# Self-attention scores on half-height row tiles, with paired score steps and a smaller key-spread buffer

A Trainium2 kernel in raw Bass, reviewed for correctness before it was run.

## The reference

~~~python
import numpy as np
import jax
import jax.numpy as jnp
def _softmax(x, axis=-1):
    return jax.nn.softmax(x, axis=axis)
def _gelu(x):
    return jax.nn.gelu(x, approximate=True)
def _silu(x):
    return jax.nn.silu(x)
def _sigmoid(x):
    return jax.nn.sigmoid(x)
def _layernorm(x, axis=-1, eps=1e-05):
    m = jnp.mean(x, axis=axis, keepdims=True)
    v = jnp.var(x, axis=axis, keepdims=True)
    return (x - m) / jnp.sqrt(v + eps)
def _scatter_add(tgt, idx, src, axis=0):
    return tgt.at[idx].add(src)
def _segment_sum(src, seg, n):
    return jax.ops.segment_sum(src, seg, n)
kernel_name = 'mk_decoder_postln_d1_seqx_r4_defcd9'
def setup_inputs(seed: int=0):
    np.random.seed(seed)
    _w = jnp.asarray
    def _rec_inputs():
        import jax
        import jax.numpy as jnp
        _rk = jax.random.key(seed)
        x = -0.0002928 + 1 * jax.random.normal(jax.random.fold_in(_rk, 1), (16, 100, 256), jnp.float32)
        _lenS = 100 - jax.random.randint(jax.random.fold_in(_rk, 7), (16,), 0, max(1, 100 // 4) + 1, jnp.int32)
        _lenS2 = 361 - jax.random.randint(jax.random.fold_in(_rk, 8), (16,), 0, max(1, 361 // 4) + 1, jnp.int32)
        _ctx_1024P = jax.random.normal(jax.random.fold_in(_rk, 11), (16, 16, 256), jnp.float32)
        _ctx_1024c = jax.random.dirichlet(jax.random.fold_in(_rk, 511), 0.3 * jnp.ones((16,), jnp.float32), (16, 361))
        _ctx_1024t = jnp.einsum('bsk,bkd->bsd', _ctx_1024c, _ctx_1024P)
        _ctx_1024t = _ctx_1024t * jax.lax.rsqrt(jnp.mean(jnp.square(_ctx_1024t)) + 1e-12) * 0.953939
        ctx_1024 = -1.39393e-06 + 0.999914 * (_ctx_1024t + 0.3 * jax.random.normal(jax.random.fold_in(_rk, 611), (16, 361, 256), jnp.float32))
        return (x, ctx_1024, _lenS2)
    x, ctx_1024, _lenS2 = _rec_inputs()
    def _L0_attn_setup():
        import jax, jax.numpy as jnp
        import numpy as np
        D_MODEL = 256
        N_HEADS = 16
        HEAD_DIM = D_MODEL // N_HEADS
        SCALE = HEAD_DIM ** (-0.5)
        def apply_rotary(x):
            seq_len = x.shape[-2]
            freqs = 10000.0 ** (jnp.arange(0, HEAD_DIM, 2.0, dtype=jnp.float32) / HEAD_DIM)
            t = jnp.arange(seq_len, dtype=jnp.float32)
            angles = t[:, None] * freqs[None, :]
            sin = jnp.sin(angles)[None, None]
            cos = jnp.cos(angles)[None, None]
            x1, x2 = (x[..., ::2], x[..., 1::2])
            return jnp.concatenate([x1 * cos - x2 * sin, x2 * cos + x1 * sin], axis=-1)
        key = jax.random.key(seed)
        ks = jax.random.split(key, 5)
        B, T = (2, 512)
        std = D_MODEL ** (-0.5)
        return {'x': jax.random.normal(ks[0], (B, T, D_MODEL), dtype=jnp.float32), 'qkv_w': jax.random.normal(ks[1], (D_MODEL, 3 * D_MODEL), dtype=jnp.float32) * std, 'qkv_b': jnp.zeros((3 * D_MODEL,), dtype=jnp.float32), 'out_w': jax.random.normal(ks[2], (D_MODEL, D_MODEL), dtype=jnp.float32) * std, 'out_b': jnp.zeros((D_MODEL,), dtype=jnp.float32)}
    _L0_attn_all = _L0_attn_setup()
    _L0_attn_in = {k: v for k, v in _L0_attn_all.items() if k in ('qkv_w', 'qkv_b', 'out_w', 'out_b')}
    del _L0_attn_all
    def _L0_xattn_setup():
        import jax, jax.numpy as jnp
        import numpy as np
        import math
        B, S, DM, H, DK, DV = (2, 512, 256, 16, 64, 64)
        NEG = -1000000.0
        key = jax.random.key(seed)
        ks = jax.random.split(key, 12)
        inp = {'queries': jax.random.normal(ks[0], (B, S, DM), jnp.float32), 'keys': jax.random.normal(ks[1], (B, S, DM), jnp.float32), 'values': jax.random.normal(ks[2], (B, S, DM), jnp.float32), 'WQ': jax.random.normal(ks[3], (H, DM, DK), jnp.float32) / math.sqrt(DM), 'bQ': jax.random.normal(ks[4], (H, DK), jnp.float32) * 0.02, 'WK': jax.random.normal(ks[5], (H, DM, DK), jnp.float32) / math.sqrt(DM), 'bK': jax.random.normal(ks[6], (H, DK), jnp.float32) * 0.02, 'WV': jax.random.normal(ks[7], (H, DM, DV), jnp.float32) / math.sqrt(DM), 'bV': jax.random.normal(ks[8], (H, DV), jnp.float32) * 0.02, 'WO': jax.random.normal(ks[9], (H * DV, DM), jnp.float32) / math.sqrt(H * DV), 'bO': jax.random.normal(ks[10], (DM,), jnp.float32) * 0.02, 'source_seq_len': jax.random.randint(ks[11], (B,), 1, S + 1).astype(jnp.int64)}
        return inp
    _L0_xattn_all = _L0_xattn_setup()
    _L0_xattn_in = {k: v for k, v in _L0_xattn_all.items() if k in ('WQ', 'bQ', 'WK', 'bK', 'WV', 'bV', 'WO', 'bO')}
    del _L0_xattn_all
    def _L0_ffn_setup():
        import jax, jax.numpy as jnp
        import numpy as np
        B, S, D, E, F = (2, 512, 256, 14, 512)
        key = jax.random.key(seed)
        k = jax.random.split(key, 4)
        h = jax.random.normal(k[0], (B, S, D), dtype=jnp.float32)
        router_w = jax.random.normal(k[1], (D, E), dtype=jnp.float32) * 0.02
        w1 = jax.random.uniform(k[2], (E, D, F), dtype=jnp.float32, minval=-1.0, maxval=1.0) * float(np.sqrt(6.0 / D))
        w2 = jax.random.uniform(k[3], (E, F, D), dtype=jnp.float32, minval=-1.0, maxval=1.0) * float(np.sqrt(6.0 / F))
        b1 = jnp.zeros((E, F), dtype=jnp.float32)
        b2 = jnp.zeros((E, D), dtype=jnp.float32)
        return {'h': h, 'router_w': router_w, 'w1': w1, 'b1': b1, 'w2': w2, 'b2': b2}
    _L0_ffn_all = _L0_ffn_setup()
    _L0_ffn_in = {k: v for k, v in _L0_ffn_all.items() if k in ('router_w', 'w1', 'b1', 'w2', 'b2')}
    del _L0_ffn_all
    return {'x': x, 'ctx_1024': ctx_1024, '_lenS2': _lenS2, 'L0_attn_qkv_w': _L0_attn_in['qkv_w'], 'L0_attn_qkv_b': _L0_attn_in['qkv_b'], 'L0_attn_out_w': _L0_attn_in['out_w'], 'L0_attn_out_b': _L0_attn_in['out_b'], 'L0_xattn_WQ': _L0_xattn_in['WQ'], 'L0_xattn_bQ': _L0_xattn_in['bQ'], 'L0_xattn_WK': _L0_xattn_in['WK'], 'L0_xattn_bK': _L0_xattn_in['bK'], 'L0_xattn_WV': _L0_xattn_in['WV'], 'L0_xattn_bV': _L0_xattn_in['bV'], 'L0_xattn_WO': _L0_xattn_in['WO'], 'L0_xattn_bO': _L0_xattn_in['bO'], 'L0_ffn_router_w': _L0_ffn_in['router_w'], 'L0_ffn_w1': _L0_ffn_in['w1'], 'L0_ffn_b1': _L0_ffn_in['b1'], 'L0_ffn_w2': _L0_ffn_in['w2'], 'L0_ffn_b2': _L0_ffn_in['b2']}
def reference(x, ctx_1024, _lenS2, L0_attn_qkv_w, L0_attn_qkv_b, L0_attn_out_w, L0_attn_out_b, L0_xattn_WQ, L0_xattn_bQ, L0_xattn_WK, L0_xattn_bK, L0_xattn_WV, L0_xattn_bV, L0_xattn_WO, L0_xattn_bO, L0_ffn_router_w, L0_ffn_w1, L0_ffn_b1, L0_ffn_w2, L0_ffn_b2):
    import jax
    import jax.numpy as jnp
    def _L0_attn_ref(x, qkv_w, qkv_b, out_w, out_b):
        import jax, jax.numpy as jnp
        import numpy as np
        D_MODEL = 256
        N_HEADS = 16
        HEAD_DIM = D_MODEL // N_HEADS
        SCALE = HEAD_DIM ** (-0.5)
        def apply_rotary(x):
            seq_len = x.shape[-2]
            freqs = 10000.0 ** (jnp.arange(0, HEAD_DIM, 2.0, dtype=jnp.float32) / HEAD_DIM)
            t = jnp.arange(seq_len, dtype=jnp.float32)
            angles = t[:, None] * freqs[None, :]
            sin = jnp.sin(angles)[None, None]
            cos = jnp.cos(angles)[None, None]
            x1, x2 = (x[..., ::2], x[..., 1::2])
            return jnp.concatenate([x1 * cos - x2 * sin, x2 * cos + x1 * sin], axis=-1)
        B, T, D = x.shape
        qkv = x @ qkv_w + qkv_b
        q, k, v = jnp.split(qkv, 3, axis=-1)
        def to_heads(a):
            return a.reshape(B, T, N_HEADS, HEAD_DIM).transpose(0, 2, 1, 3)
        q, k, v = (to_heads(q), to_heads(k), to_heads(v))
        q = apply_rotary(q)
        k = apply_rotary(k)
        scores = jnp.einsum('bhqd,bhkd->bhqk', q, k) * SCALE
        weights = jax.nn.softmax(scores, axis=-1)
        attn = jnp.einsum('bhqk,bhkd->bhqd', weights, v)
        attn = attn.transpose(0, 2, 1, 3).reshape(B, T, D)
        return attn @ out_w + out_b
    def _L0_xattn_ref(queries, keys, values, WQ, bQ, WK, bK, WV, bV, WO, bO, source_seq_len):
        import jax, jax.numpy as jnp
        import numpy as np
        import math
        B, S, DM, H, DK, DV = (2, 512, 256, 16, 64, 64)
        NEG = -1000000.0
        Bq, Sq, _ = queries.shape
        Sk = keys.shape[1]
        Q = jnp.einsum('bsd,hdk->bhsk', queries, WQ) + bQ[None, :, None, :]
        K = jnp.einsum('btd,hdk->bhtk', keys, WK) + bK[None, :, None, :]
        V = jnp.einsum('btd,hdv->bhtv', values, WV) + bV[None, :, None, :]
        scores = jnp.einsum('bhsk,bhtk->bhst', Q, K) / math.sqrt(Q.shape[-1])
        causal_ok = jnp.arange(Sk)[None, :] <= jnp.arange(Sq)[:, None]
        pad_ok = jnp.arange(Sk)[None, :] < source_seq_len[:, None]
        allowed = causal_ok[None, None, :, :] & pad_ok[:, None, None, :]
        attn = jax.nn.softmax(jnp.where(allowed, scores, NEG), axis=-1)
        heads = jnp.einsum('bhst,bhtv->bhsv', attn, V)
        concat = heads.transpose(0, 2, 1, 3).reshape(Bq, Sq, -1)
        return concat @ WO + bO
    def _L0_ffn_ref(h, router_w, w1, b1, w2, b2):
        import jax, jax.numpy as jnp
        import numpy as np
        B, S, D, E, F = (2, 512, 256, 14, 512)
        Bb, Ss, Dd = h.shape
        x = h.reshape(-1, Dd)
        logits = x @ router_w
        assignments = jnp.argmax(logits, axis=-1)
        probs = jax.nn.softmax(logits, axis=-1)
        weights = jnp.take_along_axis(probs, assignments[:, None], axis=1)[:, 0]
        hid = jnp.einsum('nd,edf->nef', x, w1) + b1
        hid = jax.nn.gelu(hid, approximate=False)
        all_out = jnp.einsum('nef,efd->ned', hid, w2) + b2
        sel = jnp.take_along_axis(all_out, assignments[:, None, None], axis=1)[:, 0, :]
        moe_out = (sel * weights[:, None]).reshape(Bb, Ss, Dd)
        return moe_out
    x = _layernorm(x + _L0_attn_ref(x, L0_attn_qkv_w, L0_attn_qkv_b, L0_attn_out_w, L0_attn_out_b), axis=-1)
    x = _layernorm(x + _L0_xattn_ref(x, ctx_1024, ctx_1024, L0_xattn_WQ, L0_xattn_bQ, L0_xattn_WK, L0_xattn_bK, L0_xattn_WV, L0_xattn_bV, L0_xattn_WO, L0_xattn_bO, _lenS2), axis=-1)
    x = _layernorm(x + _L0_ffn_ref(x, L0_ffn_router_w, L0_ffn_w1, L0_ffn_b1, L0_ffn_w2, L0_ffn_b2), axis=-1)
    return x
_drawn_inputs = setup_inputs
def setup_inputs(seed=0):
    import zlib
    import numpy as np
    out = dict(_drawn_inputs(seed))
    spreads = {'L0_attn_qkv_b': (0.0, 0.1),
     'L0_attn_out_b': (0.0, 0.1),
     'L0_ffn_b1': (0.0, 0.669),
     'L0_ffn_b2': (0.0, 0.668)}
    factors = {'L0_xattn_bQ': 5.932, 'L0_xattn_bK': 8.0}
    for name, (base, spread) in spreads.items():
        noise = np.random.default_rng([zlib.crc32(name.encode()), seed]).standard_normal(out[name].shape)
        drawn = base * np.exp(spread * noise) if base else spread * noise
        out[name] = jnp.asarray(drawn.astype(out[name].dtype))
    for name, factor in factors.items():
        out[name] = (out[name] * factor).astype(out[name].dtype)
    return out
~~~

## The kernel before

This version passed the check below.

Parts that the change does not touch are left out, as marked.

~~~python
from contextlib import ExitStack
import numpy as np
import concourse.bass as bass
from concourse import mybir
F32 = mybir.dt.float32
F32R = mybir.dt.float32r
BF16 = mybir.dt.bfloat16
I32 = mybir.dt.int32
ALU = mybir.AluOpType
ACT = mybir.ActivationFunctionType
AX_X = mybir.AxisListType.X
B, T, D = 16, 100, 256
TK = 361
H = 16
HD = D // H
DK = 64
DC = H * DK
NE, F = 14, 512
P = 128
KC = D // P
GB = 4
NG = B // GB
GT = GB * T
UH = 4
UW = UH * T
UB = H // UH
NU = GB * UB
PAIRS = DC // P
EB = 6
MORE = (B * T - 1) // P
ET = -(-(NE + MORE) // EB)
SLOTS = 3
NEG = -1.0e6
EPS = 1e-5
OUT_OF_RANGE = 4096
class Signal:
# ... lines 37 to 40 left out
    def value(self, turn, name):
        return turn * self.count + self.place[name]
    def at(self, turn, name):
        return self.sem, self.value(turn, name)
    def end(self, turn):
        return self.sem, turn * self.count + self.count
    def mark(self, instruction, name):
        assert name in self.place, name
        instruction.then_inc(self.sem, 1)
class Banked:
    def __init__(self, sem, name, plan, first, bank_of):
        self.of_step = {}
        for own, kinds in (("self", OWN), ("rest", [k for k in PROJECTIONS if k not in OWN])):
            for p in range(2):
                steps = [s for s in plan if s[0] in kinds and bank_of[s] == p]
                steps = [s for s in first if s in steps] + [s for s in steps if s not in first]
                signal = Signal(sem(f"{name}_{own}{p}"), steps)
                for step in steps:
                    self.of_step[step] = signal
    def at(self, turn, step):
        return self.of_step[step].at(turn, step)
    def mark(self, instruction, step):
        self.of_step[step].mark(instruction, step)
    def ends(self, it, first):
        out = []
        for signal in dict.fromkeys(self.of_step.values()):
            ahead = [s for s in first if s in signal.place]
            out.append(signal.at(it + 1, ahead[-1]) if ahead else signal.end(it))
        return out
FIRST = [("xT", 0), ("qk", 0), ("rotary", 0), ("v", 0), ("qkT", 0), ("xT", 1)]
COPIED_BY_VECTOR = {9, 10, 12, 15, 16, 17, 18, 19, 20, 21, 28}
PLAN = [
    ('scores', 0), ('qk', 1), ('sums', 0),
    ('scores', 1),
    ('scores', 2), ('v', 1), ('turn', 0), ('rotary', 1), ('xT', 2), ('qkT', 1), ('sums', 1),
    ('scores', 3), ('cT', 0), ('sums', 2), ('sums', 3), ('pv', 0), ('qk', 2), ('turn', 1),
    ('scores', 4), ('rotary', 2), ('pv', 1), ('sums', 4), ('pv_out', 0), ('cT', 1), ('turn', 2),
    ('scores', 5), ('pv', 2), ('sums', 5), ('turn', 3),
    ('scores', 6), ('cT', 2), ('qkT', 2), ('pv_out', 1), ('pv', 3), ('turn', 4), ('sums', 6), ('v', 2),
    ('scores', 7), ('sums', 7), ('xT', 3), ('pv', 4), ('turn', 5),
    ('scores', 8), ('out', 0), ('qk', 3), ('sums', 8), ('cT', 3), ('pv', 5), ('turn', 6),
    ('scores', 9), ('K', 0), ('pv', 6), ('rotary', 3), ('turn', 7),
    ('scores', 10), ('sums', 9), ('qkT', 3), ('norm1', 0), ('turn', 8), ('pv_out', 2), ('sums', 10), ('pv_out', 3),
    ('K', 1),
    ('scores', 11), ('pv', 7), ('v', 3), ('turn', 9),
    ('scores', 12), ('out', 1), ('sums', 11), ('pv', 8), ('pv', 9), ('yT', 0), ('K', 2), ('norm1', 1), ('turn', 10),
    ('scores', 13), ('sums', 12), ('pv', 10), ('turn', 11), ('sums', 13), ('pv_out', 4), ('yT', 1), ('K', 3),
    ('scores', 14), ('pv', 11), ('turn', 12), ('pv_out', 5), ('K', 4), ('sums', 14),
    ('scores', 15), ('pv', 12), ('turn', 13), ('sums', 15), ('out', 2), ('V', 0, 0), ('turn', 14), ('norm1', 2),
    ('pv', 13), ('pv_out', 6), ('V', 0, 1), ('yT', 2), ('turn', 15), ('pv', 14), ('pv_out', 7), ('K', 5), ('pv', 15),
    ('V', 1, 0), ('out', 3), ('K', 6), ('norm1', 3), ('V', 1, 1), ('yT', 3), ('K', 7), ('Q', 0), ('Q', 1), ('Q', 2),
    ('Q', 3),
    ('scores', 16), ('Q', 4), ('Q', 5),
    ('scores', 17), ('Q', 6), ('sums', 16), ('Q', 7), ('sums', 17),
    ('scores', 18), ('turn', 16),
    ('scores', 19), ('sums', 18), ('turn', 17),
    ('scores', 20), ('pv', 16), ('sums', 19), ('turn', 18), ('pv_out', 8), ('pv', 17),
    ('scores', 21), ('turn', 19), ('sums', 20),
    ('scores', 22), ('sums', 21), ('pv', 18), ('V', 2, 0), ('pv_out', 9), ('sums', 22), ('pv', 19), ('turn', 20),
    ('scores', 23), ('turn', 21), ('sums', 23),
    ('scores', 24), ('wo', 0), ('sums', 24), ('pv', 20), ('norm2', 0), ('pv_out', 10), ('turn', 22),
    ('scores', 25), ('pv', 21), ('V', 2, 1), ('turn', 23),
    ('scores', 26), ('pv', 22), ('rT', 0), ('sums', 25), ('turn', 24), ('pv', 23), ('sums', 26),
    ('scores', 27), ('pv_out', 11), ('V', 3, 0), ('V', 3, 1),
    ('scores', 28), ('turn', 25), ('sums', 27), ('wo', 1), ('turn', 26), ('pv', 24), ('logits', 0), ('pv_out', 12),
    ('sums', 28), ('pv', 25),
    ('scores', 29), ('turn', 27),
    ('scores', 30), ('norm2', 1), ('pv', 26), ('sums', 29), ('pv', 27), ('turn', 28), ('pv_out', 13), ('sums', 30),
    ('scores', 31), ('pv', 28), ('sums', 31), ('turn', 29), ('rT', 1), ('wo', 2), ('turn', 30), ('pv_out', 14),
    ('xT', 0), ('pv', 29), ('turn', 31), ('norm2', 2), ('pv', 30), ('qk', 0), ('pv_out', 15), ('pv', 31),
    ('logits', 1), ('rotary', 0), ('rT', 2), ('wo', 3), ('v', 0), ('norm2', 3), ('logits', 2), ('qkT', 0), ('rT', 3),
    ('xT', 1), ('logits', 3),
]
def attention_plan(splits=()):
    steps = []
    for step in PLAN:
        steps.append(step)
        if step[0] == "sums" and step[1] + 1 in splits:
            steps.append(("split", EARLY_PIECES + splits.index(step[1] + 1)))
    return steps
PROJECTIONS = ("xT", "qk", "v", "qkT", "cT", "K", "out", "yT", "V", "Q", "wo", "rT", "logits")
OWN = ("xT", "qk", "v", "qkT")
EARLY_PIECES = 3
SPLIT_STEPS = (3, 4, 6, 7, 8, 11, 12, 13)
PIECES = {"qk": 2, "v": 2, "out": 3, "K": 5, "V": 7, "Q": 9, "wo": 11}
SPLIT = ("xT", "cT", "yT")
def post_ln_decoder(nc, x, ctx, lens, qkv_w, qkv_b, out_w, out_b, WQ, bQ, WK, bK, WV, bV, WO, bO,
                    router_w, w1, b1, w2, b2, out):
    freqs = np.power(np.float32(10000.0), np.arange(0, HD, 2, dtype=np.float32) / np.float32(HD)).astype(np.float32)
    angles = (np.arange(T, dtype=np.float32)[:, None] * freqs[None, :]).astype(np.float32)
    cos, sin = np.cos(angles).astype(np.float32), np.sin(angles).astype(np.float32)
    rotary_table = np.concatenate([cos, cos, -sin, sin], axis=1)
    later = (np.arange(T)[None, :] > np.arange(T)[:, None]).astype(np.float32)
    own_head = HD ** -0.5 * (np.arange(P)[:, None] // HD == np.arange(P // HD)[None, :]).astype(np.float32)
    def const(name, a):
        return nc.inline_tensor(np.ascontiguousarray(a, np.float32), name=name).ap()
    c_ident = const("c_ident", np.eye(P))
    c_rotary = const("c_rotary", rotary_table)
    c_later = const("c_later", later)
    c_iota = const("c_iota", np.tile(np.arange(P), (P, 1)))
    c_own = const("c_own", own_head)
    c_before = const("c_before", np.triu(np.ones((T, T)), 1))
    c_experts_before = const("c_experts_before", np.tile(np.triu(np.ones((NE, NE)), 1).T.reshape(1, -1), (P, 1)))
    c_token = const("c_token", np.tile(np.arange(T)[:, None], (1, 1)))
    c_batch = const("c_batch", np.tile(np.arange(B)[None, :], (T, 1)))
    c_filled = const("c_filled", np.tile(P * (1 + np.arange(MORE))[None, :], (P, 1)))
    ctx_mean = nc.dram_tensor("ctx_mean", [B, T, D], F32, kind="Internal").ap()
    rows = nc.dram_tensor("token_rows", [B * T, D], F32, kind="Internal").ap()
    plan, first = attention_plan(), FIRST
    first_turn_plan = attention_plan(splits=SPLIT_STEPS)
    last_turn_plan = [step for step in plan if step not in first]
    bank_of = {s: k % 2 for k, s in enumerate([s for s in plan if s[0] in PROJECTIONS])}
    bank_order = [[s for s in bank_of if bank_of[s] == p] for p in range(2)]
    top = ExitStack()
    with top:
        def sem(name):
            return top.enter_context(nc.semaphore(name))
        def psum(name, dt=F32):
            return top.enter_context(nc.psum_tensor(name, [P, 512], dt))
        def sb(name, shape, dt=F32, stack=top):
            return stack.enter_context(nc.sbuf_tensor(name, shape, dt))
        bank = [psum(f"bank{k}") for k in range(8)]
        ident = sb("ident", [P, P])
        iota = sb("iota", [P, P])
        half_power = sb("half_power", [P, 1])
        logits_all = sb("logits_all", [T, B, NE])
        att = ExitStack()
        with att:
            def ab(name, shape, dt=F32):
                return sb(name, shape, dt, att)
            Wqkv = [ab(f"Wqkv_{p}", [P, KC, 3 * D], F32R) for p in "hl"]
            Wout = [ab(f"Wout_{p}", [P, KC, D], F32R) for p in "hl"]
            WQs = [ab(f"WQ_{p}", [P, KC, DC], F32R) for p in "hl"]
            WKs = [ab(f"WK_{p}", [P, KC, DC], F32R) for p in "hl"]
            WVs = [ab(f"WV_{p}", [P, KC, DC], F32R) for p in "hl"]
            WOs = [ab(f"WO_{p}", [P, PAIRS, D], F32R) for p in "hl"]
            Wr = ab("Wr", [P, KC, NE])
            qkv_bias = ab("qkv_bias", [T, 3 * D])
            out_bias = ab("out_bias", [T, D])
            v_bias = ab("v_bias", [T, DC])
            o_bias = ab("o_bias", [T, D])
            q_bias = ab("q_bias", [P, PAIRS])
            q_bias_scaled = ab("q_bias_scaled", [P, PAIRS])
            k_bias = ab("k_bias", [P, PAIRS])
            rotary = ab("rotary", [T, 4 * (HD // 2)])
            later_sb = ab("later_sb", [T, T])
            own = ab("own", [P, P // HD])
            ident_neg = ab("ident_neg", [T, T], BF16)
            len_i = ab("len_i", [T, B], I32)
            len_f = ab("len_f", [T, B])
            mask_b = ab("mask_b", [T, GB, T], BF16)
            xs = ab("xs", [T, GB, D])
            cy = ab("cy", [T, GB, D])
            xT = [ab(f"xT_{p}", [P, KC, T], F32R) for p in "hl"]
            cT = [ab(f"cT_{p}", [P, KC, GT], F32R) for p in "hl"]
            yT = [ab(f"yT_{p}", [P, KC, GT], F32R) for p in "hl"]
            qk = ab("qk", [T, 2 * D])
            rot = ab("rot", [T, 2 * D])
            rot_b = ab("rot_b", [T, 2 * D])
            rT = ab("rT", [P, KC, T])
            qkT = ab("qkT", [P, 2, 2 * KC, T])
            kD = ab("kD", [P, 2, KC, P // HD, T])
            vS = ab("vS", [T, 2, H, 2 * HD])
            probs = ab("probs", [T, SLOTS, UW])
            probsT = ab("probsT", [T, 2, UW])
            neg_max = ab("neg_max", [T, SLOTS, UH])
            row_sum = ab("row_sum", [T, SLOTS, UH])
            row_inv = ab("row_inv", [T, SLOTS, UH])
            oS = [ab(f"oS_{p}", [P, KC, T], F32R) for p in "hl"]
            oX = [ab(f"oX_{p}", [P, PAIRS, T], F32R) for p in "hl"]
            qX = ab("qX", [P, PAIRS, GT])
            kX = ab("kX", [P, GB, PAIRS, 2, T])
            vX = ab("vX", [T, 2, DC])
            y1 = ab("y1", [T, GB, D])
            added = ab("added", [T, D])
            stats = ab("stats", [T, 6])
            waiter = ab("waiter", [1, 1])
            fixed_mark = ab("fixed_mark", [1, 1])
            mean_var = ab("mean_var", [T, 2])
            var_eps = ab("var_eps", [T, 1])
            rstd = ab("rstd", [T, 1])
            keys_flat = kX[:, :, :, :, :].rearrange("p j m h t -> p (j m h t)")
            fix_a, fix_b = keys_flat[:, 0:D], keys_flat[:, D:2 * D]
            len_row = ab("len_row", [1, B], I32)
            sc_bank, pt_bank, pv_bank, pj_bank = bank[0:2], bank[2:4], bank[4:6], bank[6:8]
            def spread_keys(j, c):
                keys = qkT[:, j % 2, KC + c, :].unsqueeze(1).broadcast_to([P, P // HD, T])
                return kD[:, j % 2, c, :, :], keys, own[:, :].unsqueeze(2).broadcast_to([P, P // HD, T])
            small_in = sem("small_in")
            late_in = sem("late_in")
            lens_in = sem("lens_in")
            raw_in = [sem(f"raw_in{k}") for k in range(3)]
            weights_hi = sem("weights_hi")
            weights_lo = sem("weights_lo")
            set_up = sem("set_up")
            late_set = sem("late_set")
            ctx_fixed = sem("ctx_fixed")
            fix_dma = [sem(f"fix_dma{b}") for b in range(B)]
            fix_step = [sem(f"fix_step{b}") for b in range(B)]
            x_in = sem("x_in")
            c_in = sem("c_in")
            y_stored = sem("y_stored")
            units = list(range(2 * NU))
            jobs = list(range(NU))
            scores_ready = Signal(sem("scores_ready"), units)
            max_ready = Signal(sem("max_ready"), units)
            exp_ready = Signal(sem("exp_ready"), units)
            inv_ready = Signal(sem("inv_ready"), units)
            probs_ready = Signal(sem("probs_ready"), units)
            turned = Signal(sem("turned"), units)
            probsT_ready = Signal(sem("probsT_ready"), units)
            pv_done = Signal(sem("pv_done"), units)
            o_high = Signal(sem("o_high"), jobs)
            o_low = Signal(sem("o_low"), jobs)
            pj_ready = Banked(sem, "ready", plan, first, bank_of)
            pj_taken = Banked(sem, "taken", plan, first, bank_of)
            part_high = {k: Signal(sem(f"{k}_high"), [(k, j) for j in range(GB)]) for k in SPLIT}
            rot_steps = Signal(sem("rot_steps"), [(j, k) for j in range(GB) for k in range(2)])
            keys_ready = [Signal(sem(f"keys_ready{c}"), list(range(GB))) for c in range(KC)]
            x_biased = Signal(sem("x_biased"), list(range(GB)))
            y1_biased = Signal(sem("y1_biased"), list(range(GB)))
            ln_names = [s for s in plan if s[0] in ("out", "wo")]
            ln_stats = Signal(sem("ln_stats"), ln_names)
            ln_mean = Signal(sem("ln_mean"), ln_names)
# ... lines 265 to 268 left out
            BEFORE_LOOP, LAST = -1, NG - 1
            def first_turn(it):
                return isinstance(it, int) and it <= 0
            first_of_kind = [("qk", 0), ("v", 0), ("out", 0), ("K", 0), ("V", 0, 0), ("Q", 0), ("wo", 0)]
            def before_loop(it):
                return isinstance(it, int) and it == BEFORE_LOOP
            def last_turn(it):
                return isinstance(it, int) and it == LAST
            def turn_of(step, it):
                return it + 1 if step in first else it
            block = att.enter_context(nc.Block())
            def pieces():
                out = []
                def add(parts, cut, source):
                    out.append((cut(parts[0]), cut(parts[1]), source))
                for c in range(KC):
                    add(Wqkv, lambda t: t[:, c, :], [qkv_w[c * P:(c + 1) * P, :]])
# ... lines 286 to 289 left out
                for c in range(2):
                    m = slice(c * PAIRS // 2, (c + 1) * PAIRS // 2)
                    add(WOs, lambda t: t[:, m, :].rearrange("p c w -> p (c w)"), [WO.rearrange("(m p) n -> p m n", p=P)[:, m, :]])
                return out
            weight_pieces = pieces()
            slots = qX[:, :, :].rearrange("p m t -> p (m t)")[:, 0:3 * DC].rearrange("p (s w) -> p s w", s=3)
            def raw(k):
                return slots[:, k % 3, 0:weight_pieces[k][0].shape[1]]
            def raw_there(k):
                return raw_in[k % 3], 16 * (k // 3 + 1)
            N_SMALL = 5 * 16
            N_LATE = 7 * 16
            @block.sync
            def _(sp):
                def load_piece(k):
# ... lines 305 to 310 left out
                    sp.dma_start(target, source).then_inc(raw_in[k % 3], 16)
                bc = lambda ap, n, w: ap.rearrange("(o n) -> o n", o=1).broadcast_to([n, w])
                sp.dma_start(len_row[:, :], lens.rearrange("(o n) -> o n", o=1)).then_inc(lens_in, 16)
                sp.dma_start(len_i[:, :], bc(lens, T, B)).then_inc(lens_in, 16)
# ... lines 315 to 318 left out
                for dst, src in (
                    (rotary[:, :], c_rotary), (own[:, :], c_own),
                    (qkv_bias[:, :], bc(qkv_b, T, 3 * D)), (out_bias[:, :], bc(out_b, T, D)),
                ):
                    sp.dma_start(dst, src).then_inc(small_in, 16)
                load_piece(EARLY_PIECES - 1)
                for dst, src in (
                    (later_sb[:, :], c_later), (iota[:, :], c_iota),
                    (v_bias[:, :], bV.rearrange("(o h) k -> o (h k)", o=1).broadcast_to([T, DC])),
                    (o_bias[:, :], bc(bO, T, D)),
                    (k_bias[:, :], bK.rearrange("(m two) k -> (two k) m", two=2)),
# ... lines 330 to 358 left out
            def _(pool):
# ... lines 360 to 386 left out
                def do(step, it):
                    g = turn_of(step, it)
                    kind, n = step[0], step[1]
                    if first_turn(it) and step == ("cT", 0):
                        pool.wait_ge(late_in, N_LATE)
                    if kind == "rotary":
# ... lines 393 to 408 left out
                    elif kind == "yT":
                            pool.wait_ge(*pj_ready.at(g, ("yT", n)))
                            y1_biased.mark(pool.tensor_tensor(y1[:, n, :], y1[:, n, :], o_bias[:, :], ALU.add), n)
                def turn(steps, it):
                    for step in steps:
                        do(step, it)
# ... lines 415 to 421 left out
            def _(act):
# ... lines 423 to 429 left out
                def do(step, it):
# ... lines 431 to 496 left out
                    elif kind == "rT":
                        act.wait_ge(*pj_ready.at(g, step))
                        pj_taken.mark(act.copy(rT[:, :, :], ps[:, 0:KC * T].rearrange("p (c t) -> p c t", c=KC)), step)
                def turn(steps, it):
                    for step in steps:
                        do(step, it)
# ... lines 503 to 511 left out
            def _(dve):
# ... lines 513 to 532 left out
                def do(step, it):
# ... lines 534 to 560 left out
                    elif kind == "rotary":
# ... lines 562 to 569 left out
                        if n:
                            dve.wait_ge(*pj_ready.at(g, ("qkT", n - 1)))
                        for s in range(2):
                            dve.tensor_tensor(out4[:, :, s, :], pairs[:, :, s, :], table(0), ALU.mult)
# ... lines 574 to 591 left out
                    elif kind == "scores":
                        s = n % SLOTS
                        src = sc_bank[n % 2][0:T, 0:UW].rearrange("p (h k) -> p h k", h=UH)
                        dve.wait_ge(*scores_ready.at(g, n))
                        max_ready.mark(dve.tensor_reduce(neg_max[:, s, :], src, AX_X, ALU.max, negate=True), n)
                    elif kind == "sums":
                        s = n % SLOTS
                        dve.wait_ge(*exp_ready.at(g, n))
                        inv_ready.mark(dve.reciprocal(row_inv[:, s, :], row_sum[:, s, :]), n)
                    elif kind == "turn" and n in COPIED_BY_VECTOR:
                        dve.wait_ge(*turned.at(g, n))
                        if n >= 2:
                            dve.wait_ge(*pv_done.at(g, n - 2))
                        probsT_ready.mark(dve.tensor_copy(probsT[:, n % 2, :], pt_bank[n % 2][0:T, 0:UW]), n)
                    elif kind == "pv_out":
                        dve.wait_ge(*o_high.at(g, n))
                        if n < NU // 2:
                            i = dve.tensor_tensor(oS[1][:, n % 2, :], pv_bank[n % 2][:, 0:T], oS[0][:, n % 2, :].bitcast(F32), ALU.subtract)
                        else:
                            m4 = ((n - NU // 2) % 2) * 4
                            i = dve.tensor_tensor(oX[1][:, m4:m4 + 4, :], pv_bank[n % 2][:, 0:4 * T].rearrange("p (c t) -> p c t", c=4),
                                                  oX[0][:, m4:m4 + 4, :].bitcast(F32), ALU.subtract)
                        o_low.mark(i, n)
                    elif kind == "V":
                        half = step[2]
                        dve.wait_ge(*pj_ready.at(g, step))
                        if n >= 2:
                            dve.wait_ge(*pv_done.at(g, NU + UB * (n - 1) - 1))
                        w = slice(half * 512, (half + 1) * 512)
                        pj_taken.mark(dve.tensor_tensor(vX[:, n % 2, w], ps[0:T, :], v_bias[:, w], ALU.add), step)
                    elif kind == "out":
# ... lines 623 to 633 left out
                    elif kind == "logits":
                        dve.wait_ge(*pj_ready.at(g, step))
                        i = dve.tensor_copy(logits_all[:, bass.ds(g * GB + n, 1), :].rearrange("p o e -> p (o e)"), ps[0:T, 0:NE])
                        pj_taken.mark(i, step)
                def turn(steps, it):
                    for step in steps:
                        do(step, it)
                    for last in pj_ready.ends(it, () if last_turn(it) else first):
                        dve.wait_ge(*last)
                    dve.wait_ge(*probs_ready.end(it))
# ... lines 644 to 646 left out
                with dve.Fori(1, NG - 1) as it:
                    turn(plan, it)
                turn(last_turn_plan, LAST)
            @block.tensor
            def _(pe):
                pe.wait_ge(small_in, N_SMALL)
                pe.wait_ge(set_up, 2)
                def taken(turn, steps, but=None):
                    last = {}
                    for step in sorted(steps, key=lambda s: pj_taken.of_step[s].place[s]):
                        last[pj_taken.of_step[step]] = step
                    for signal, step in last.items():
                        if signal is not but:
                            pe.wait_ge(*signal.at(turn, step))
                def three(ps, lefts, rights):
                    pairs = [(0, 0), (0, 1), (1, 0)]
                    n = len(lefts[0])
                    for k in range(n):
                        for q, (a, b) in enumerate(pairs):
                            i = pe.matmul(ps, lefts[a][k], rights[b][k], start=(k == 0 and q == 0),
                                          stop=(k == n - 1 and q == 2))
                    return i
                def do(step, it):
                    g = turn_of(step, it)
                    kind, n = step[0], step[1]
                    if first_turn(it) and step == ("scores", NU):
                        pe.wait_ge(late_in, N_LATE)
                        pe.wait_ge(late_set, 4)
                    if first_turn(it) and step in first_of_kind:
                        pe.wait_ge(weights_lo, PIECES[kind])
                    if kind in PROJECTIONS:
                        p = bank_of[step]
                        ps = pj_bank[p]
                        bank_before = [s for s in bank_order[p][:bank_order[p].index(step)] if (s in first or not before_loop(it)) and not (s in first and last_turn(it))]
                        own_signal = None
                        if bank_before:
                            own_signal = pj_taken.of_step[bank_before[-1]]
# ... lines 684 to 688 left out
                    if kind in ("xT", "cT", "yT", "rT"):
# ... lines 690 to 695 left out
                        elif kind == "yT":
                            pe.wait_ge(*ln_done.at(g, ("out", n)))
                            src = y1[:, n, :]
                        else:
                            pe.wait_ge(*ln_done.at(g, ("wo", n)))
                            src = cy[:, n, :]
# ... lines 702 to 704 left out
                    elif kind in ("qk", "v"):
                        lo, hi = (0, 2 * D) if kind == "qk" else (2 * D, 3 * D)
                        i = three(ps[0:T, 0:hi - lo], [[t[:, c, :] for c in range(KC)] for t in xT],
                                  [[t[:, c, lo:hi] for c in range(KC)] for t in Wqkv])
                        pj_ready.mark(i, step)
                    elif kind == "qkT":
                        pe.wait_ge(*rot_steps.at(g, (n, 1)))
                        for c in range(2 * KC):
                            i = pe.transpose(ps[:, c * T:(c + 1) * T], rot[:, c * P:(c + 1) * P], ident[0:T, 0:T])
                        pj_ready.mark(i, step)
                    elif kind in ("K", "Q"):
                        if kind == "K":
                            W, rhs = WKs, cT
                        else:
                            W, rhs = WQs, yT
                        i = three(ps[:, 0:GT], [[t[:, c, n * P:(n + 1) * P] for c in range(KC)] for t in W],
                                  [[t[:, c, :] for c in range(KC)] for t in rhs])
                        pj_ready.mark(i, step)
                    elif kind == "V":
                        w = slice(step[2] * 512, (step[2] + 1) * 512)
                        i = three(ps[0:T, :], [[t[:, c, n * T:(n + 1) * T] for c in range(KC)] for t in cT],
                                  [[t[:, c, w] for c in range(KC)] for t in WVs])
                        pj_ready.mark(i, step)
                    elif kind == "out":
                        pe.wait_ge(*o_low.at(g, 2 * n + 1))
                        i = three(ps[0:T, 0:D], [[t[:, c, :] for c in range(KC)] for t in oS],
                                  [[t[:, c, :] for c in range(KC)] for t in Wout])
                        pj_ready.mark(i, step)
                    elif kind == "wo":
                        pe.wait_ge(*o_low.at(g, NU // 2 + 2 * n + 1))
                        i = three(ps[0:T, 0:D], [[t[:, m, :] for m in range(PAIRS)] for t in oX],
                                  [[t[:, m, :] for m in range(PAIRS)] for t in WOs])
                        pj_ready.mark(i, step)
                    elif kind == "logits":
                        for c in range(KC):
                            i = pe.matmul(ps[0:T, 0:NE], rT[:, c, :], Wr[:, c, :], start=(c == 0), stop=(c == KC - 1))
                        pj_ready.mark(i, step)
                    elif kind == "scores":
                        ps = sc_bank[n % 2]
                        if n >= 2:
                            pe.wait_ge(*exp_ready.at(g, n - 2))
                        if n < NU:
                            j, c = n // UB, n % UB
                            if c % 2 == 0:
                                pe.wait_ge(*keys_ready[c // 2].at(g, j))
                            i = pe.matmul(ps[0:T, 0:UW], qkT[:, j % 2, c // 2, :],
                                          kD[:, j % 2, c // 2, (c % 2) * UH:(c % 2 + 1) * UH, :].rearrange("p h t -> p (h t)"),
                                          start=True, stop=True)
                        else:
                            j, c = (n - NU) // UB, n % UB
                            if j == 0:
                                taken(g, [("Q", 2 * c), ("Q", 2 * c + 1), ("K", 2 * c), ("K", 2 * c + 1)])
                            pe.wait_ge(*mask_ready.at(g, j))
                            pe.matmul(ps[0:T, 0:UW].rearrange("p (h t) -> p h t", h=UH), ident_neg[:, :],
                                      mask_b[:, j, :].unsqueeze(1).broadcast_to([T, UH, T]), start=True, stop=False, skip_group_check=True)
                            for q in range(2):
                                m = 2 * c + q
                                i = pe.matmul(ps[0:T, q * 2 * T:(q + 1) * 2 * T], qX[:, m, j * T:(j + 1) * T],
                                              kX[:, j, m, :, :].rearrange("p h t -> p (h t)"), start=False, stop=(q == 1), skip_group_check=True)
                        scores_ready.mark(i, n)
                    elif kind == "turn":
                        pe.wait_ge(*probs_ready.at(g, n))
                        if n >= 2:
                            pe.wait_ge(*probsT_ready.at(g, n - 2))
                        for h in range(UH):
                            i = pe.transpose(pt_bank[n % 2][0:T, h * T:(h + 1) * T], probs[:, n % SLOTS, h * T:(h + 1) * T], ident[0:T, 0:T])
                        turned.mark(i, n)
                    elif kind == "pv":
                        job = n // 2
                        ps = pv_bank[job % 2]
                        pe.wait_ge(*probsT_ready.at(g, n))
                        if job >= 2 and n % 2 == 0:
                            pe.wait_ge(*o_low.at(g, job - 2))
                        for h in range(UH):
                            pt = probsT[:, n % 2, h * T:(h + 1) * T]
                            if n < NU:
                                j = n // UB
                                head = (n % UB) * UH + h
                                if h == 0:
                                    taken(g, [("v", j)])
                                r = 32 * ((head // 2) % 4)
                                i = pe.matmul(ps[r:r + 32, 0:T], vS[:, j % 2, head, :], pt, start=(head % 2 == 0), stop=(head % 2 == 1), skip_group_check=True)
                            else:
                                j = (n - NU) // UB
                                head = (n % UB) * UH + h
                                if h == 0:
                                    taken(g, [("V", j, head * DK // 512)])
# ... lines 792 to 794 left out
                        pv_done.mark(i, n)
                def turn(steps, it):
                    for step in steps:
                        do(step, it)
                    for last in pj_taken.ends(it, () if last_turn(it) else first):
                        pe.wait_ge(*last)
                for step in first:
                    do(step, BEFORE_LOOP)
                turn(first_turn_plan, 0)
                with pe.Fori(1, NG - 1) as it:
                    turn(plan, it)
                turn(last_turn_plan, LAST)
        experts_block(nc, top, sem, sb, bank, ident, iota, half_power, logits_all, rows,
                      c_before, c_experts_before, c_token, c_batch, c_filled, w1, b1, w2, b2, out)
def experts_block(nc, top, sem, sb, bank, ident, iota, half_power, logits_all, rows,
                  c_before, c_experts_before, c_token, c_batch, c_filled, w1, b1, w2, b2, out):
    NX = EB * (ET + 1)
    FT = F // P
    EARLY_WEIGHTS = 3
    EARLY = 2
# ... lines 815 to 921 left out
    RANKS = slice(0, B * NE)
    block = top.enter_context(nc.Block())
    @block.sync
    def _(sp):
# ... lines 926 to 934 left out
        for k in range(EARLY_WEIGHTS):
            load_first(k)
        sp.dma_start(b2r[:, :, :], b2.rearrange("(o e) d -> o e d", o=1).broadcast_to([P, NE, D])).then_inc(b2_in, 16)
        sp.wait_ge(rows_asked, 1)
        for k in range(EARLY_WEIGHTS, EB):
# ... lines 940 to 1036 left out
    def _(pool):
# ... lines 1038 to 1057 left out
        with pool.Fori(0, ET) as g:
            used = pool.value_load(turn_used[0:1, bass.ds(g, 1)])
            with pool.If(used > 0):
                for k in range(EB):
# ... lines 1062 to 1069 left out
                    pool.indirect_dma_start(out=out.rearrange("b t d -> (b t) d"), out_offset=bass.IndirectOffsetOnAxis(ap=store_x[k][:, :], axis=0),
                                            in_=res[k][:, :], in_offset=None, bounds_check=B * T - 1, oob_is_err=False).then_inc(out_stored[k], 16)
                    pool.wait_ge(*y_summed.at(g, k))
                    gather(k, g * EB + (EB + k), load_x_ready.sem, load_x_ready.value(g, k))
    @block.vector
    def _(dve):
# ... lines 1076 to 1118 left out
        link(dve.tensor_tensor(blk_f[:, :], away[:, :], expert_own[:, :], ALU.add))
        dve.tensor_tensor(at_blk[:, :, 0, :], iota[0:T, 0:NX].unsqueeze(1).broadcast_to([T, B, NX]), wide(blk_f[:, :], T, NX), ALU.is_equal).then_inc(blocks_marked, 1)
        dve.tensor_tensor(at_row[:, :, :], iota[0:T, :].unsqueeze(1).broadcast_to([T, B, P]), wide(row_f[:, :], T, P), ALU.is_equal)
        dve.wait_ge(blocks_marked, 1)
# ... lines 1123 to 1130 left out
        dve.tensor_copy(expert_i[:, 0:NE], iota[:, 0:NE])
        dve.tensor_scalar(expert_i[:, NE:NX], expert_f[:, :], float(NE - 1), None, ALU.min).then_inc(expert_ready, 1)
        dve.tensor_scalar(turn_used[:, :], iota[:, 0:ET], float(EB), n_used[:, :], ALU.mult, ALU.is_lt).then_inc(expert_ready, 1)
        dve.wait_ge(inverted, 1)
# ... lines 1135 to 1168 left out
_INS = ["x", "ctx_1024", "_lenS2", "L0_attn_qkv_w", "L0_attn_qkv_b", "L0_attn_out_w", "L0_attn_out_b",
        "L0_xattn_WQ", "L0_xattn_bQ", "L0_xattn_WK", "L0_xattn_bK", "L0_xattn_WV", "L0_xattn_bV",
        "L0_xattn_WO", "L0_xattn_bO", "L0_ffn_router_w", "L0_ffn_w1", "L0_ffn_b1", "L0_ffn_w2", "L0_ffn_b2"]
_OUTS = [((B, T, D), "float32")]
def kernel(**inputs):
# ... lines 1174 to 1179 left out
    for name in _INS:
        a = _np.ascontiguousarray(inputs[name])
        arrays[f"in_{name}_dram"] = a
        args.append(nc.dram_tensor(f"in_{name}_dram", a.shape, _mybir.dt.from_np(a.dtype), kind="ExternalInput").ap())
    for i, (shape, dtype) in enumerate(_OUTS):
        dt = _mybir.dt.from_np(_np.dtype(dtype))
        args.append(nc.dram_tensor(f"out_{i}_dram", shape, dt, kind="ExternalOutput").ap())
# ... lines 1187 to 1191 left out
~~~

## The change

The self-attention score matmul of a unit contracts over all 128 partitions, although its four heads occupy only 64 of them. The change contracts each unit over its own 64 rows, so the even and odd units of a chunk sit in different row groups of the PE array and can overlap. The helper `paired` puts the two score steps of each pair next to each other in the shared plan. Spread keys then need four head columns rather than eight, which halves `kD`, shrinks `own` and halves the elementwise work of building them.

~~~diff
--- before.py
+++ after.py
@@ -110,11 +110,20 @@
     ('xT', 0), ('pv', 29), ('turn', 31), ('norm2', 2), ('pv', 30), ('qk', 0), ('pv_out', 15), ('pv', 31),
     ('logits', 1), ('rotary', 0), ('rT', 2), ('wo', 3), ('v', 0), ('norm2', 3), ('logits', 2), ('qkT', 0), ('rT', 3),
     ('xT', 1), ('logits', 3),
 ]
+def paired(plan):
+    steps = []
+    for step in plan:
+        if step[0] == "scores" and step[1] < NU:
+            if step[1] % 2:
+                steps += [("scores", step[1] - 1), step]
+        else:
+            steps.append(step)
+    return steps
 def attention_plan(splits=()):
     steps = []
-    for step in PLAN:
+    for step in paired(PLAN):
         steps.append(step)
         if step[0] == "sums" and step[1] + 1 in splits:
             steps.append(("split", EARLY_PIECES + splits.index(step[1] + 1)))
     return steps
@@ -130,9 +139,9 @@
     angles = (np.arange(T, dtype=np.float32)[:, None] * freqs[None, :]).astype(np.float32)
     cos, sin = np.cos(angles).astype(np.float32), np.sin(angles).astype(np.float32)
     rotary_table = np.concatenate([cos, cos, -sin, sin], axis=1)
     later = (np.arange(T)[None, :] > np.arange(T)[:, None]).astype(np.float32)
-    own_head = HD ** -0.5 * (np.arange(P)[:, None] // HD == np.arange(P // HD)[None, :]).astype(np.float32)
+    own_head = HD ** -0.5 * (np.arange(P)[:, None] % (P // 2) // HD == np.arange(UH)[None, :]).astype(np.float32)
     def const(name, a):
         return nc.inline_tensor(np.ascontiguousarray(a, np.float32), name=name).ap()
     c_ident = const("c_ident", np.eye(P))
     c_rotary = const("c_rotary", rotary_table)
@@ -183,9 +192,9 @@
             q_bias_scaled = ab("q_bias_scaled", [P, PAIRS])
             k_bias = ab("k_bias", [P, PAIRS])
             rotary = ab("rotary", [T, 4 * (HD // 2)])
             later_sb = ab("later_sb", [T, T])
-            own = ab("own", [P, P // HD])
+            own = ab("own", [P, UH])
             ident_neg = ab("ident_neg", [T, T], BF16)
             len_i = ab("len_i", [T, B], I32)
             len_f = ab("len_f", [T, B])
             mask_b = ab("mask_b", [T, GB, T], BF16)
@@ -198,9 +207,9 @@
             rot = ab("rot", [T, 2 * D])
             rot_b = ab("rot_b", [T, 2 * D])
             rT = ab("rT", [P, KC, T])
             qkT = ab("qkT", [P, 2, 2 * KC, T])
-            kD = ab("kD", [P, 2, KC, P // HD, T])
+            kD = ab("kD", [P, 2, KC, UH, T])
             vS = ab("vS", [T, 2, H, 2 * HD])
             probs = ab("probs", [T, SLOTS, UW])
             probsT = ab("probsT", [T, 2, UW])
             neg_max = ab("neg_max", [T, SLOTS, UH])
@@ -223,10 +232,10 @@
             fix_a, fix_b = keys_flat[:, 0:D], keys_flat[:, D:2 * D]
             len_row = ab("len_row", [1, B], I32)
             sc_bank, pt_bank, pv_bank, pj_bank = bank[0:2], bank[2:4], bank[4:6], bank[6:8]
             def spread_keys(j, c):
-                keys = qkT[:, j % 2, KC + c, :].unsqueeze(1).broadcast_to([P, P // HD, T])
-                return kD[:, j % 2, c, :, :], keys, own[:, :].unsqueeze(2).broadcast_to([P, P // HD, T])
+                keys = qkT[:, j % 2, KC + c, :].unsqueeze(1).broadcast_to([P, UH, T])
+                return kD[:, j % 2, c, :, :], keys, own[:, :].unsqueeze(2).broadcast_to([P, UH, T])
             small_in = sem("small_in")
             late_in = sem("late_in")
             lens_in = sem("lens_in")
             raw_in = [sem(f"raw_in{k}") for k in range(3)]
@@ -746,10 +755,11 @@
                         if n < NU:
                             j, c = n // UB, n % UB
                             if c % 2 == 0:
                                 pe.wait_ge(*keys_ready[c // 2].at(g, j))
-                            i = pe.matmul(ps[0:T, 0:UW], qkT[:, j % 2, c // 2, :],
-                                          kD[:, j % 2, c // 2, (c % 2) * UH:(c % 2 + 1) * UH, :].rearrange("p h t -> p (h t)"),
+                            rows_of = slice((c % 2) * (P // 2), (c % 2 + 1) * (P // 2))
+                            i = pe.matmul(ps[0:T, 0:UW], qkT[rows_of, j % 2, c // 2, :],
+                                          kD[rows_of, j % 2, c // 2, :, :].rearrange("p h t -> p (h t)"),
                                           start=True, stop=True)
                         else:
                             j, c = (n - NU) // UB, n % UB
                             if j == 0:
~~~

## The check

The check is the build for the chip, then a run in the instruction-level simulator with its race detector on. The run must end, and the outputs must be finite and agree with the reference within bounds. The ways it can end:

A. it passes
B. a data race: two accesses to the same memory (SBUF, PSUM or DRAM) that nothing orders, a PSUM bank conflict among them
C. a semaphore race: a wait that different increments can meet, or an increment or clear that is not ordered with a wait and can change what the wait sees
D. deadlock or hang: instructions wait on each other for ever, whether the build finds the cycle, the simulator stops, or the run times out
E. NaN or inf turns up in an output or on the way
F. wrong values: finite, but they differ from the reference by more than the check allows
G. a read of memory that was never written or still holds another tile's data, or an access out of bounds
H. the build refuses the kernel: no space, an operand or instruction that the hardware rules do not allow, or a check of the builder such as low-precision accumulation
I. the chip stops the program with an error

## The review, before the run

**Layout and values.** The new mask is `np.arange(P)[:, None] % (P // 2) // HD == np.arange(UH)[None, :]`. Rows 0–63 give heads 0–3 of the chunk, and rows 64–127 give heads 4–7 in the same four columns. Unit `c` reads `rows_of` 0:64 or 64:128 of chunk `c // 2`, which holds heads 4c to 4c+3. Every product that was dropped had a zero factor, so the arithmetic is unchanged.

**Shapes.** `own`, `c_own`, `kD` and both broadcasts in `spread_keys` all use `UH` = 4. The right operand is `[64, 400]` and the left is `[64, 100]`. The output fits one bank. SBUF use falls.

**Row tiles.** Both operands start at partition 0 or 64, which are legal row positions. The two units write `sc_bank[0]` and `sc_bank[1]`, so the two row tiles never share a PSUM bank. Each is a single `start=True, stop=True` group.

**Keys.** The wait on `keys_ready[c // 2]` is made only for even `c`. The even unit directly precedes the odd one on PE, so the wait covers both.

**Projection banks.** `bank_of` looks only at `PROJECTIONS` steps, whose relative order `paired` keeps. The `pj_ready` and `pj_taken` counts therefore stand. The per-unit `Signal` counts, `scores_ready` to `pv_done`, come from `units` and do not depend on plan order.

**Order of steps within each engine.** This is the place that deserves the least trust. `paired` drops an even score step where it stood and emits it in front of the odd one, so even scores move later. All other steps stay put, including the `sums` step that consumes the even unit. The plan opens with:

`('scores', 0), ('qk', 1), ('sums', 0), ('scores', 1)`

After pairing it reads `qk 1, sums 0, scores 0, scores 1`. The vector engine walks this list in order.

- At `sums 0` it runs `dve.wait_ge(*exp_ready.at(g, n))`, with g = 0 and n = 0. `end` equals a full count per turn, so the wait is for the first increment.
- `exp_ready` for unit 0 comes from the exponential on the scalar engine. That code is not shown, but the exponential must use `neg_max` and wait for `max_ready` of unit 0.
- `max_ready` of unit 0 is marked only in the vector engine's own `scores` branch, by `max_ready.mark(dve.tensor_reduce(neg_max...` . That instruction now sits behind the wait.

So the vector engine waits on the scalar engine, which waits on an instruction queued behind the vector engine's own wait. No other engine marks `max_ready`. PE can still issue scores 0 and 1, but it then stalls at `turn 0`, which needs `probs_ready` of unit 0.

The same inversion occurs wherever `sums n` for even n stands before `scores n+1`. Reading `PLAN`, that holds for n = 0, 4, 6, 8, 10 and 14. Units 2 and 12 escape, because their `sums` come after scores 3 and 13. Odd units are safe because their score steps do not move. Cross-attention units 16–31 are not paired.

The first inversion is in turn 0, right after the `first` steps. Both `plan` and `first_turn_plan` pass through `paired`, so no turn avoids it. The extra `split` steps hang on `sums` and do not alter that opening.

**Could something else fail first?** Until that point the changed writes are the narrower `own` load and the narrower `kD` build, the latter ordered by the unchanged `keys_ready`. The two early score matmuls go to separate banks. No new race, uninitialised read or illegal operand appears before the stall.

**Repair.** Emit both score steps at the even unit's place, or move each even `sums` behind its pair and recheck the waits that follow.

Chances: A 3%, B 1%, C 1%, D 91%, E 0%, F 1%, G 1%, H 2%, I 0%.

Forecast: D.

## The result

The version deadlocked.

~~~text
DeadlockException: Deadlock detected!
simulate(): machine quiescent with 34 timeline(s) still parked — deadlock:
  core 0 I-1100: parked on DeviceAcquire { device: Engine { engine: Activation, component: WAIT_STAGE }, role: OTHER, parts: DeviceParts { mask: 65535, mode: 0 } }
  core 0 I-1100: parked on SemWait { wait: SyncWait { sync_type: semaphore, id: 147, ant_name: Some("max_ready"), wait_mode: sem_ge_imm, wait_value: Some(1), wait_reg: None }, receive_overhead_ns: 8 }
  core 0 I-1101: parked on DeviceAcquire { device: Engine { engine: Activation, component: WAIT_STAGE }, role: OTHER, parts: DeviceParts { mask: 65535, mode: 0 } }
  core 0 I-1102: parked on DeviceAcquire { device: Engine { engine: Activation, component: WAIT_STAGE }, role: OTHER, parts: DeviceParts { mask: 65535, mode: 0 } }
  core 0 I-1103: parked on DeviceAcquire { device: Engine { engine: Activation, component: WAIT_STAGE }, role: OTHER, parts: DeviceParts { mask: 65535, mode: 0 } }
  core 0 I-1105: parked on DeviceAcquire { device: Engine { engine: Activation, component: WAIT_STAGE }, role: OTHER, parts: DeviceParts { mask: 65535, mode: 0 } }
  core 0 I-1106: parked on DeviceAcquire { device: Engine { engine: Activation, component: WAIT_STAGE }, role: OTHER, parts: DeviceParts { mask: 65535, mode: 0 } }
  core 0 I-1107: parked on DeviceAcquire { device: Engine { engine: Activation, component: ISSUE_QUEUE }, role: OTHER, parts: DeviceParts { mask: 65535, mode: 0 } }
  core 0 I-1107: parked on DeviceAcquire { device: Engine { engine: Activation, component: SEQ }, role: OTHER, parts: DeviceParts { mask: 65535, mode: 0 } }
  core 0 I-110: parked on SemWait { wait: SyncWait { sync_type: semaphore, id: 107, ant_name: Some("weights_lo"), wait_mode: sem_ge_imm, wait_value: Some(4), wait_reg: None }, receive_overhead_ns: 0 }
  core 0 I-2476: parked on SemWait { wait: SyncWait { sync_type: semaphore, id: 148, ant_name: Some("exp_ready"), wait_mode: sem_ge_imm, wait_value: Some(1), wait_reg: None }, receive_overhead_ns: 7 }
  core 0 I-2478: parked on DeviceAcquire { device: Engine { engine: DVE, component: WAIT_STAGE }, role: OTHER, parts: DeviceParts { mask: 65535, mode: 0 } }
  core 0 I-2480: parked on DeviceAcquire { device: Engine { engine: DVE, component: WAIT_STAGE }, role: OTHER, parts: DeviceParts { mask: 65535, mode: 0 } }
  core 0 I-2482: parked on DeviceAcquire { device: Engine { engine: DVE, component: WAIT_STAGE }, role: OTHER, parts: DeviceParts { mask: 65535, mode: 0 } }
[cut]
~~~

## The repair

A later version passed the same check. Against the failing version:

~~~diff
--- before.py
+++ after.py
@@ -109,20 +109,20 @@
     ('scores', 31), ('pv', 28), ('sums', 31), ('turn', 29), ('rT', 1), ('wo', 2), ('turn', 30), ('pv_out', 14),
     ('xT', 0), ('pv', 29), ('turn', 31), ('norm2', 2), ('pv', 30), ('qk', 0), ('pv_out', 15), ('pv', 31),
     ('logits', 1), ('rotary', 0), ('rT', 2), ('wo', 3), ('v', 0), ('norm2', 3), ('logits', 2), ('qkT', 0), ('rT', 3),
     ('xT', 1), ('logits', 3),
 ]
 def paired(plan):
     steps = []
     for step in plan:
         if step[0] == "scores" and step[1] < NU:
-            if step[1] % 2:
-                steps += [("scores", step[1] - 1), step]
+            if step[1] % 2 == 0:
+                steps += [step, ("scores", step[1] + 1)]
         else:
             steps.append(step)
     return steps
 def attention_plan(splits=()):
     steps = []
     for step in paired(PLAN):
         steps.append(step)
         if step[0] == "sums" and step[1] + 1 in splits:
             steps.append(("split", EARLY_PIECES + splits.index(step[1] + 1)))
~~~

## Why

**The fault.** It is in the helper `paired`:

`if step[1] % 2:`
`    steps += [("scores", step[1] - 1), step]`

An even score step is dropped where it stood and emitted only in front of the odd one. Every even self-attention score step therefore moves later in the plan. The `sums` steps that consume it do not move.

`PLAN` opens with `('scores', 0), ('qk', 1), ('sums', 0), ('scores', 1)`. After `paired` the order is qk 1, sums 0, scores 0, scores 1. `attention_plan` builds both `plan` and `first_turn_plan` from this list, so turn 0 already has the inverted order.

**The cycle, in code order on the vector engine.**

- First comes the waiter, sums 0: `dve.wait_ge(*exp_ready.at(g, n))`.
- Behind it comes the holder, scores 0: `max_ready.mark(dve.tensor_reduce(neg_max[:, s, :], src, AX_X, ALU.max, negate=True), n)`.

The scalar engine waits for `max_ready` of unit 0. The vector engine raises that only after its wait for `exp_ready` of unit 0, and `exp_ready` comes from the scalar engine's exponential. The exponential's code is left out. The trace shows the scalar engine's wait for `max_ready`; that this engine raises `exp_ready` is inferred from the names and from the stall.

**The message.** `value` gives `turn * self.count + self.place[name]`, with a count of 32 here. The lines that set `place` are left out, but `end` is a full count per turn, so places should run from 1 and a wait value of 1 is unit 0 of turn 0.

I-1100 is parked on `max_ready` at 1, with other instructions queued at the Activation wait stage. I-2476 is parked on `exp_ready` at 1. I-2478, I-2480 and I-2482 wait for the DVE wait stage, as instructions stuck behind it would. These are the two halves of the cycle.

The `weights_lo` wait for 4 fits as a consequence. `split` steps in the first turn follow `sums` steps, and the first of them stands after sums 2. The code that raises `weights_lo` is left out.

**The repair.** The condition becomes `if step[1] % 2 == 0:` and the body becomes `steps += [step, ("scores", step[1] + 1)]`. The even score step stays where `PLAN` has it and the odd one moves up to join it. No self-attention score step then comes later than in `PLAN`, so every `sums` step again follows the score step it depends on. The opening becomes scores 0, scores 1, qk 1, sums 0.

This cures the fault. The vector engine's reduction of unit 0 now precedes its wait on the result, and the later version passed the whole check, with the race detector and the comparison of values.

Those two lines are the entire repair. The `rows_of` slices, the new `own_head` mask and the smaller `kD` and `own` stand unchanged in the version that passed, so they had no part in the deadlock.

**Not settled.** Units 4, 6, 8, 10 and 14 show the same inversion, but the failing run never got that far. The printed trace is cut, and none of its lines names the tensor engine, so where that engine stopped is not shown.

## On a chip

A chip would very probably hang as well, though this was not run there. The Trainium skill's page "TensorE: Matmul & The Clock Gate" says the ScalarE and VectorE queues are strict FIFO, so the reduction cannot overtake the wait in front of it. The page "Debugging Trainium Hangs" lists unsatisfiable semaphore waits among the causes of a kernel hang.

## The review in hindsight

The review was right in letter and cause. The deciding step was to write out the opening after pairing, "`qk 1, sums 0, scores 0, scores 1`", and then walk it as the vector engine does. That put `exp_ready` in front of the `max_ready` mark it depends on. The trace shows waits on the same two semaphores, each for value 1, and the first repair it proposed, "Emit both score steps at the even unit's place", is the one that passed.

One statement went further than the code shown: "PE can still issue scores 0 and 1, but it then stalls at `turn 0`". In the paired list v 1 stands between scores 1 and turn 0, and some of the tensor engine's waits for a projection step are in lines left out. The printed trace does not say where that engine stopped. The forecast did not depend on it, because the cycle closes between the vector and scalar engines alone.

## What to carry to other kernels

When one list of steps drives several in-order engines, moving a step later moves it later on every engine that handles it and also handles a step it passes. Before regrouping, write the new order out and check, for each engine, that no wait stands in front of an instruction on that same engine which the awaited result needs. To bring a producer pair together, pulling the second step up to the first passed the check here; pushing the first down to the second carried it past its consumer.
